# A change to a kernel

A Trainium2 kernel in Tile. Each change is traced through the code before it is run; then its result is given, and at the end why.

## The reference

~~~python
import numpy as np
import jax
import jax.numpy as jnp
def _softmax(x, axis=-1):
    return jax.nn.softmax(x, axis=axis)
def _gelu(x):
    return jax.nn.gelu(x, approximate=True)
def _silu(x):
    return jax.nn.silu(x)
def _sigmoid(x):
    return jax.nn.sigmoid(x)
def _layernorm(x, axis=-1, eps=1e-5):
    m = jnp.mean(x, axis=axis, keepdims=True)
    v = jnp.var(x, axis=axis, keepdims=True)
    return (x - m) / jnp.sqrt(v + eps)
def _scatter_add(tgt, idx, src, axis=0):
    return tgt.at[idx].add(src)
def _segment_sum(src, seg, n):
    return jax.ops.segment_sum(src, seg, n)
kernel_name = 'mk_conv_preact_d2_conv_nchw768_ffd36f'
def setup_inputs(seed: int = 0):
    np.random.seed(seed)
    _w = jnp.asarray
    def _rec_inputs():
        import jax
        import jax.numpy as jnp
        _gk = jax.random.key(seed)
        x = -0.0001538 + 1 * jax.random.normal(jax.random.fold_in(_gk, 1), (8, 768, 32, 32), jnp.float32)
        return x
    x = _rec_inputs()
    def _L0_conv_setup():
        import jax, jax.numpy as jnp
        import numpy as np
        NUM_HEADS = 12
        key = jax.random.key(seed)
        k1, k2, k3 = jax.random.split(key, 3)
        B, C, H, W = (8, 768, 32, 32)
        x = jax.random.normal(k1, (B, C, H, W), dtype=jnp.float32)
        W_qkv = jax.random.normal(k2, (3 * C, C), dtype=jnp.float32) * C ** (-0.5)
        W_proj = jax.random.normal(k3, (C, C), dtype=jnp.float32) * C ** (-0.5)
        b_proj = jnp.zeros((C,), dtype=jnp.float32)
        return {'x': x, 'W_qkv': W_qkv, 'W_proj': W_proj, 'b_proj': b_proj}
    _L0_conv_all = _L0_conv_setup()
    _L0_conv_in = {k: v for k, v in _L0_conv_all.items() if k in ('W_qkv', 'W_proj', 'b_proj', )}
    del _L0_conv_all
    def _L1_conv_setup():
        import jax, jax.numpy as jnp
        import numpy as np
        K = 7
        PAD = K // 2
        EPS = 1e-12
        def _offsets():
            offs = []
            offs += [(i, i) for i in range(K)]
            offs += [(i, K // 2) for i in range(K)]
            offs += [(i, K - 1 - i) for i in range(K)]
            offs += [(K // 2, i) for i in range(K)]
            return offs
        key = jax.random.key(seed)
        k1, k2, k3 = jax.random.split(key, 3)
        B, C, H, W = (8, 768, 64, 64)
        OUT_C = 768
        feature = jax.random.normal(k1, (B, C, H, W), dtype=jnp.float32)
        conv_w = jax.random.normal(k2, (OUT_C, C + 4 * K), dtype=jnp.float32) * 0.02
        conv_b = jax.random.normal(k3, (OUT_C,), dtype=jnp.float32) * 0.02
        return {'feature': feature, 'conv_w': conv_w, 'conv_b': conv_b}
    _L1_conv_all = _L1_conv_setup()
    _L1_conv_in = {k: v for k, v in _L1_conv_all.items() if k in ('conv_w', 'conv_b', )}
    del _L1_conv_all
    return {
        "x": x,
        "L0_conv_W_qkv": _L0_conv_in["W_qkv"],
        "L0_conv_W_proj": _L0_conv_in["W_proj"],
        "L0_conv_b_proj": _L0_conv_in["b_proj"],
        "L1_conv_conv_w": _L1_conv_in["conv_w"],
        "L1_conv_conv_b": _L1_conv_in["conv_b"],
    }
def reference(x, L0_conv_W_qkv, L0_conv_W_proj, L0_conv_b_proj, L1_conv_conv_w, L1_conv_conv_b):
    import jax
    import jax.numpy as jnp
    def _L0_conv_ref(x, W_qkv, W_proj, b_proj):
        import jax, jax.numpy as jnp
        import numpy as np
        NUM_HEADS = 12
        B, C, H, W = x.shape
        N = H * W
        nh = NUM_HEADS
        hd = C // nh
        scale = hd ** (-0.5)
        x_flat = jnp.swapaxes(x.reshape(B, C, N), 1, 2)
        qkv = x_flat @ W_qkv.T
        qkv = qkv.reshape(B, N, 3, nh, hd).transpose(2, 0, 3, 1, 4)
        q, k, v = (qkv[0], qkv[1], qkv[2])
        var_v = jnp.var(v, axis=-1, ddof=1, keepdims=True)
        var_k = jnp.var(k, axis=-1, ddof=1, keepdims=True)
        scores = var_v @ jnp.swapaxes(var_k, -2, -1) * scale
        attn = jax.nn.softmax(scores, axis=-1)
        out = attn @ v
        out = jnp.swapaxes(out, 1, 2).reshape(B, N, C)
        out = out @ W_proj.T + b_proj
        return jnp.swapaxes(out, 1, 2).reshape(B, C, H, W)
    def _L1_conv_ref(feature, conv_w, conv_b):
        import jax, jax.numpy as jnp
        import numpy as np
        K = 7
        PAD = K // 2
        EPS = 1e-12
        def _offsets():
            offs = []
            offs += [(i, i) for i in range(K)]
            offs += [(i, K // 2) for i in range(K)]
            offs += [(i, K - 1 - i) for i in range(K)]
            offs += [(K // 2, i) for i in range(K)]
            return offs
        b, c, h, w = feature.shape
        norm = jnp.sqrt(jnp.sum(feature * feature, axis=1, keepdims=True))
        feat_n = feature / jnp.maximum(norm, EPS)
        feat_pad = jnp.pad(feat_n, ((0, 0), (0, 0), (PAD, PAD), (PAD, PAD)))
        corr = jnp.stack([jnp.sum(feat_pad[:, :, r:h + r, cc:w + cc] * feat_n, axis=1) for r, cc in _offsets()], axis=1)
        x = jnp.concatenate([feature, corr], axis=1)
        out = jnp.einsum('bchw,oc->bohw', x, conv_w) + conv_b[None, :, None, None]
        return out
    def _gn(v, G=32, eps=1e-5):
        B_, C_, H_, W_ = v.shape
        g = v.reshape(B_, G, C_ // G, H_, W_)
        m = jnp.mean(g, axis=(2, 3, 4), keepdims=True)
        s = jnp.var(g, axis=(2, 3, 4), keepdims=True)
        return ((g - m) / jnp.sqrt(s + eps)).reshape(v.shape)
    def _ln_c(v, eps=1e-6):
        m = jnp.mean(v, axis=1, keepdims=True)
        s = jnp.var(v, axis=1, keepdims=True)
        return (v - m) / jnp.sqrt(s + eps)
    def _ln_t(v, eps=1e-5):
        m = jnp.mean(v, axis=-1, keepdims=True)
        s = jnp.var(v, axis=-1, keepdims=True)
        return (v - m) / jnp.sqrt(s + eps)
    def _to_tokens(v):
        B_, C_, H_, W_ = v.shape
        return v.reshape(B_, C_, H_ * W_).transpose(0, 2, 1)
    def _from_tokens(t, like):
        B_, C_, H_, W_ = like.shape
        return t.transpose(0, 2, 1).reshape(B_, C_, H_, W_)
    x = x + _L0_conv_ref(_gn(x), L0_conv_W_qkv, L0_conv_W_proj, L0_conv_b_proj)
    x = x + _L1_conv_ref(_gn(x), L1_conv_conv_w, L1_conv_conv_b)
    return x
~~~

## The kernel

This version passes the check below.

~~~python
import concourse.bass as bass
import concourse.tile as tile
from concourse import bass_isa, mybir
from concourse._compat import with_exitstack
from concourse.masks import make_identity
F32 = mybir.dt.float32
AF = mybir.ActivationFunctionType
ALU = mybir.AluOpType
AX = mybir.AxisListType
PSUM = bass.MemoryType.PSUM
DRAM = bass.MemoryType.DRAM
P = 128
NB, C, H, W = 8, 768, 32, 32
N = H * W
J = C // P
NH, HD = 12, 64
HP = NH // 2
MT = N // P
HF = N // 2
GN_EPS = 1e-5
NORM_EPS2 = 1e-24
STEP = (33, 32, 31, 1)
PAD = 99
WIN = P + PAD
ROW = PAD + N + PAD
NCORR = 28
NROW = 14
CHUNKS = 2
EX = 6
LEAD, TAIL = 12.0, 14.0
NORM_AT = 2
def windows(ap, *dims):
    return bass.AP(tensor=ap.tensor, offset=ap.offset, ap=[list(d) for d in dims])
class Later:
    def __init__(self):
        self.units, self.jobs = 0, []
    def after(self, n, job):
        self.jobs.append((self.units + n, len(self.jobs), job))
    def unit(self):
        self.units += 1
        self._run(self.units)
    def _run(self, until):
        while due := sorted((j for j in self.jobs if j[0] <= until), key=lambda j: j[:2]):
            for j in due:
                self.jobs.remove(j)
                j[2]()
    def flush(self):
        self._run(1 << 30)
@with_exitstack
def two_layers(ctx, tc, x, wkv, wproj, bproj, wconv, wcorr, bconv, out):
    nc = tc.nc
    def pool(name, bufs, **kw):
        return ctx.enter_context(tc.tile_pool(name=name, bufs=bufs, **kw))
    const = pool("const", 1)
    xnpool = pool("xnpool", 1)
    x1pool = pool("x1pool", 1)
    fpool = pool("fpool", 1)
    vopool = pool("vopool", HP)
    o0pool = pool("o0pool", 1)
    wpool = pool("wpool", 2)
    bcpool = pool("bcpool", 4)
    expool = pool("expool", EX)
    rdpool = pool("rdpool", 1)
    junkpool = pool("junkpool", 1)
    wk = pool("wk", 3)
    uvpool = pool("uvpool", 2)
    st = pool("st", 1)
    mm = pool("mm", 3, space=PSUM)
    avp = pool("avp", 2, space=PSUM)
    smp = pool("smp", 1, space=PSUM)
    dpool = pool("dpool", 4, space=DRAM)
    dconst = pool("dconst", 1, space=DRAM)
    ctx.enter_context(tc.manual_schedule())
    later = Later()
    def work(shape, name):
        return wk.tile(shape, F32, tag="wk", name=name)
    def psum(shape, name):
        return mm.tile(shape, F32, tag="mm", name=name)
    def small(name):
        return smp.tile([P, 512], F32, tag="sm", name=name)
    xv = x.rearrange("b (p j) n -> b p j n", j=J)
    ov = out.rearrange("b (p j) n -> b p j n", j=J)
    def load(pl, tag, b):
        t = pl.tile([P, J, N], F32, tag=tag, name=f"{tag}{b}")
        for j in range(J):
            nc.sync.dma_start(out=t[:, j, :], in_=xv[b, :, j, :])
        return t
    kinds = {"k": wkv[:, :, 0:C], "v": wkv[:, :, C : 2 * C], "p": wproj, "c": wconv}
    uses = ["k", "v"]
    for b in range(NB + 1):
        uses += ["c"] * (b > 0) + ["k"] * (b + 1 < NB) + ["p"] * (b < NB) + ["v"] * (b + 1 < NB)
    loaded = []
    def load_weights(engine=None):
        if len(loaded) < len(uses):
            kind = uses[len(loaded)]
            w = wpool.tile([P, J * C], F32, tag="w", name=f"w{kind}{len(loaded)}")
            src = kinds[kind]
            if kind in "kv":
                w3 = w.rearrange("p (j c) -> p j c", j=J)
                for j in range(J):
                    (engine or nc.sync).dma_start(out=w3[:, j, :], in_=src[:, j, :])
            else:
                nc.sync.dma_start(out=w.rearrange("p (a i m) -> p a i m", a=J, i=J), in_=src)
            loaded.append((kind, w))
    used = []
    def weights(kind):
        used.append(kind)
        at, w = loaded[len(used) - 1]
        assert at == kind
        return w.rearrange("p (j c) -> p j c", j=J) if kind in "kv" else w.rearrange("p (a i m) -> p a i m", a=J, i=J)
    xn = load(xnpool, "xn", 0)
    load_weights(nc.scalar)
    load_weights(nc.scalar)
    ident = const.tile([P, P], F32, name="ident")
    make_identity(nc, ident)
    group = const.tile([P, P // 4, 4], F32, name="group")
    nc.gpsimd.memset(group, 0.25)
    for base, sign in ((0, 1), (3, -1)):
        nc.gpsimd.affine_select(
            out=group, in_=group, compare_op=ALU.is_ge, fill=0.0, base=base,
            pattern=[[-4 * sign, P // 4], [0, 4]], channel_multiplier=sign,
        )
    group_m = group.rearrange("p g r -> p (g r)")
    mask = const.tile([P, 4, 3], F32, name="mask")
    nc.gpsimd.memset(mask, 1.0)
    for q in range(0, P, W):
        for line, base, cm in ((0, W - 2, -1), (2, -1, 1), (3, W - 2, -1)):
            nc.gpsimd.affine_select(
                out=mask[q : q + W, line, :], in_=mask[q : q + W, line, :], compare_op=ALU.is_ge,
                fill=0.0, base=base, pattern=[[-1, 3]], channel_multiplier=cm,
            )
    mask_m = mask.rearrange("p l j -> p (l j)")
    neghalf = const.tile([P, 4], F32, name="neghalf")
    nc.gpsimd.memset(neghalf, -0.5)
    wcorr_sb = const.tile([P, J, P], F32, name="wcorr_sb")
    nc.gpsimd.memset(wcorr_sb, 0.0)
    cs = const.tile([P, 2, HF], F32, name="cs")
    nc.gpsimd.memset(cs, 0.0)
    bproj_sb = const.tile([P, J], F32, name="bproj_sb")
    bconv_sb = const.tile([P, J], F32, name="bconv_sb")
    nc.sync.dma_start(out=bproj_sb, in_=bproj)
    nc.sync.dma_start(out=bconv_sb, in_=bconv)
    nc.sync.dma_start(out=wcorr_sb[0:NCORR, :, :], in_=wcorr)
    rows = [dconst.tile([NROW, ROW], F32, name=f"rows{i}") for i in range(2)]
    zero = work([NROW, 2 * PAD], "zero")
    nc.vector.memset(zero, 0.0)
    for r in rows:
        nc.sync.dma_start(out=r[:, 0:PAD], in_=zero[:, 0:PAD])
        nc.sync.dma_start(out=r[:, PAD + N : ROW], in_=zero[:, PAD : 2 * PAD])
    def gn_tile(name):
        return st.tile([P, 2 * J, 6], F32, tag="bn", bufs=2, name=name)
    def gn_stats(bn, t, j, hf):
        nc.vector.bn_stats(out=bn[:, 2 * j + hf, :], in_=t[:, j, hf * HF : (hf + 1) * HF])
    class Norm:
        def __init__(self, bn, name):
            self.name = name
            self.mv = st.tile([P, 2], F32, tag="mv", bufs=2, name=f"mv{name}")
            nc.vector.bn_aggr(out=self.mv, in_=bn)
        def means(self):
            name, mv = self.name, self.mv
            pm = small(f"pm{name}")
            nc.tensor.matmul(pm[:, 0:1], lhsT=group_m, rhs=mv[:, 0:1], start=True, stop=True)
            self.mean = st.tile([P, 1], F32, tag="mean", bufs=2, name=f"mean{name}")
            nc.vector.tensor_copy(self.mean, pm[:, 0:1])
            d = st.tile([P, 1], F32, tag="d", name=f"d{name}")
            nc.vector.tensor_tensor(d, mv[:, 0:1], self.mean, ALU.subtract)
            self.e = st.tile([P, 1], F32, tag="e", bufs=2, name=f"e{name}")
            nc.vector.scalar_tensor_tensor(self.e, d, d, mv[:, 1:2], ALU.mult, ALU.add)
        def spreads(self):
            name = self.name
            pv = small(f"pv{name}")
            nc.tensor.matmul(pv[:, 0:1], lhsT=group_m, rhs=self.e, start=True, stop=True)
            ve = st.tile([P, 1], F32, tag="ve", name=f"ve{name}")
            nc.vector.tensor_scalar(ve, pv[:, 0:1], GN_EPS, None, ALU.add)
            self.rstd = st.tile([P, 1], F32, tag="rstd", bufs=2, name=f"rstd{name}")
            nc.gpsimd.tensor_tensor(self.rstd, ve, neghalf[:, 0:1], ALU.pow)
        def apply(self, to, src):
            for j in range(J):
                nc.vector.tensor_scalar(to[:, j, :], src[:, j, :], self.mean, self.rstd, ALU.subtract, ALU.mult)
    def first_norm(b, xn):
        bn = gn_tile(f"bn1_{b}")
        for j in range(J):
            for hf in range(2):
                gn_stats(bn, xn, j, hf)
        norm = Norm(bn, f"a{b}")
        later.after(1, norm.means)
        later.after(2, norm.spreads)
        later.after(3, lambda: norm.apply(xn, xn))
    def head_m2(bn, m2, name):
        n = bn.shape[1]
        d = st.tile([P, 48], F32, tag="hd", name=f"hd{name}")
        s = st.tile([P, 48], F32, tag="hs", name=f"hs{name}")
        nc.vector.tensor_tensor(d[:, :n], bn[:, :, 1], bn[:, :, 4], ALU.subtract)
        nc.vector.tensor_tensor(s[:, :n], bn[:, :, 2], bn[:, :, 5], ALU.add)
        nc.vector.tensor_tensor(d[:, :n], d[:, :n], d[:, :n], ALU.mult)
        nc.vector.scalar_tensor_tensor(m2, d[:, :n], float(HD // 4), s[:, :n], ALU.mult, ALU.add)
    def to_rows(cols, dr, name):
        pt = small(f"pt{name}")
        for q in range(4):
            nc.tensor.transpose(pt[0:NH, q * P : (q + 1) * P], cols[:, q, :], ident)
        rs = work([NH, HF], f"rs{name}")
        nc.vector.tensor_copy(rs, pt[0:NH, :])
        nc.sync.dma_start(out=dr, in_=rs)
    class Keys:
        def __init__(self, b, xn):
            self.b, self.xn = b, xn
            self.km2 = st.tile([P, MT, NH], F32, tag="km2", name=f"km2_{b}")
        def group(self, n):
            t, half = n // 2, n % 2
            b = self.b
            if n == 0:
                self.w = weights("k")
            if n % 8 == 0:
                self.bn = st.tile([P, 4 * NH, 6], F32, tag="hbn", name=f"kbn{b}_{n}")
            ps = psum([P, 384], f"k{b}_{n}")
            for j in range(J):
                nc.tensor.matmul(
                    ps, lhsT=self.xn[:, j, t * P : (t + 1) * P], rhs=self.w[:, j, half * 384 : half * 384 + 384],
                    start=j == 0, stop=j == J - 1,
                )
            for h in range(HP):
                nc.vector.bn_stats(out=self.bn[:, t % 4 * NH + half * HP + h, :], in_=ps[:, h * HD : (h + 1) * HD])
            if n % 8 == 7:
                g = n // 8
                head_m2(self.bn, self.km2[:, 4 * g : 4 * g + 4, :].rearrange("p t h -> p (t h)"), f"k{b}_{g}")
            if n == 2 * MT - 1:
                load_weights()
                self.spread()
        def spread(self):
            b, km2 = self.b, self.km2
            top = st.tile([P, NH], F32, tag="top", name=f"top{b}")
            nc.vector.tensor_reduce(top, km2.rearrange("p t h -> p h t"), AX.X, ALU.max)
            most = st.tile([P, NH], F32, tag="most", name=f"most{b}")
            nc.gpsimd.partition_all_reduce(most, top, P, bass_isa.ReduceOp.max)
            self.dr = dpool.tile([NH, N], F32, tag="keys", name=f"dk{b}")
            later.after(1, lambda: self.finish(most))
        def finish(self, most):
            b = self.b
            nk = self.nk = st.tile([P, MT, NH], F32, tag="nk", bufs=2, name=f"nk{b}")
            for t in range(MT):
                nc.vector.tensor_tensor(nk[:, t, :], self.km2[:, t, :], most, ALU.subtract)
            nc.vector.tensor_scalar(nk, nk, HD ** -0.5 / (HD - 1) ** 2, None, ALU.mult)
            for g in range(2):
                later.after(1 + g, lambda g=g: to_rows(
                    nk[:, 4 * g : 4 * g + 4, :], self.dr[:, g * HF : (g + 1) * HF], f"nk{b}_{g}"
                ))
    class Values:
        def __init__(self, b, xn):
            self.b, self.xn = b, xn
            self.vt = [vopool.tile([P, MT, 2, HD], F32, tag="vo", name=f"v{b}_{hp}") for hp in range(HP)]
            self.dr = dpool.tile([NH, N], F32, tag="spread", name=f"dr{b}")
            self.m2 = st.tile([P, MT, NH], F32, tag="vm2", name=f"vm2_{b}")
        def group(self, n):
            t, half = n // 2, n % 2
            b, vt = self.b, self.vt
            if n == 0:
                self.w = weights("v")
            if n % 8 == 0:
                self.bn = st.tile([P, 4 * NH, 6], F32, tag="hbn", name=f"vbn{b}_{n}")
            ps = psum([P, 384], f"v{b}_{n}")
            for j in range(J):
                nc.tensor.matmul(
                    ps, lhsT=self.xn[:, j, t * P : (t + 1) * P], rhs=self.w[:, j, half * 384 : half * 384 + 384],
                    start=j == 0, stop=j == J - 1,
                )
            for i in range(3):
                hp = 3 * half + i
                nc.scalar.copy(vt[hp][:, t, :, :], ps[:, i * P : (i + 1) * P].rearrange("p (e d) -> p e d", e=2))
                for e in range(2):
                    nc.vector.bn_stats(out=self.bn[:, t % 4 * NH + 2 * hp + e, :], in_=vt[hp][:, t, e, :])
            if n % 8 == 7:
                g = n // 8
                m2 = self.m2[:, 4 * g : 4 * g + 4, :]
                head_m2(self.bn, m2.rearrange("p t h -> p (t h)"), f"v{b}_{g}")
                later.after(1, lambda: to_rows(m2, self.dr[:, g * HF : (g + 1) * HF], f"vm{b}_{g}"))
            if n == 2 * MT - 1:
                load_weights()
    class Pair:
        def __init__(self, b, hp, keys, values, ot):
            self.b, self.hp, self.nk, self.vt, self.m2, self.ot = b, hp, keys.nk, values.vt[hp], values.m2, ot
            self.bk, self.bc = [self.rows(r, n) for r, n in ((keys.dr, "bk"), (values.dr, "bc"))]
            self.av = avp.tile([P, 2, HF], F32, tag="av", name=f"av{b}_{hp}")
            self.sums = st.tile([P, 2, MT], F32, tag="sums", bufs=2, name=f"sums{b}_{hp}")
        def rows(self, dram, name):
            out = []
            for e in range(2):
                h = 2 * self.hp + e
                bc = bcpool.tile([P, N], F32, tag="bc", name=f"{name}{self.b}_{h}")
                nc.sync.dma_start(out=bc, in_=windows(dram[h : h + 1, :], (0, P), (1, N)))
                out.append(bc)
            return out
        def tokens(self, ts):
            b, hp = self.b, self.hp
            for t in ts:
                exs = []
                for e in range(2):
                    h = 2 * hp + e
                    ex = expool.tile([P, N], F32, tag="ex", name=f"ex{b}_{h}_{t}")
                    nc.scalar.activation(ex, self.bc[e], AF.Exp, scale=self.nk[:, t, h : h + 1])
                    exs.append(ex)
                for e in range(2):
                    h = 2 * hp + e
                    junk = junkpool.tile([P, N], mybir.dt.bfloat16, tag="junk", name=f"junk{b}_{h}_{t}")
                    nc.scalar.activation(
                        junk, self.bk[e], AF.Exp, scale=self.m2[:, t, h : h + 1], accum_out=self.sums[:, e, t : t + 1]
                    )
                for hf in range(2):
                    for e in range(2):
                        nc.tensor.matmul(
                            self.av[e * HD : (e + 1) * HD, hf, :], lhsT=self.vt[:, t, e, :],
                            rhs=exs[e][:, hf * HF : (hf + 1) * HF], start=t == 0, stop=t == MT - 1,
                        )
        def invert(self):
            self.inv = st.tile([P, 2 * MT], F32, tag="inv", bufs=2, name=f"inv{self.b}_{self.hp}")
            nc.vector.reciprocal(self.inv, self.sums.rearrange("p e t -> p (e t)"))
        def spread(self):
            b, hp = self.b, self.hp
            pt = small(f"it{b}_{hp}")
            nc.tensor.transpose(pt[0 : 2 * MT, 0:P], self.inv, ident)
            row = work([2 * MT, P], f"ir{b}_{hp}")
            nc.vector.tensor_copy(row, pt[0 : 2 * MT, 0:P])
            dr = dpool.tile([2 * MT, P], F32, tag="inv", name=f"di{b}_{hp}")
            nc.sync.dma_start(out=dr, in_=row)
            self.rd = rdpool.tile([P, N], F32, tag="rd", name=f"rd{b}_{hp}")
            for e in range(2):
                nc.sync.dma_start(
                    out=self.rd[e * HD : (e + 1) * HD, :], in_=windows(dr[e * MT : e * MT + 1, :], (0, HD), (1, N))
                )
        def finish(self):
            for hf in range(2):
                at = slice(hf * HF, (hf + 1) * HF)
                nc.vector.tensor_tensor(self.ot[:, at], self.av[:, hf, :], self.rd[:, at], ALU.mult)
    class Project:
        def __init__(self, b, ots, x1):
            self.b, self.ots, self.x1 = b, ots, x1
            self.bn = gn_tile(f"bn2_{b}")
        def group(self, n):
            hf, i = n // J, n % J
            if n == 0:
                self.w = weights("p")
            ps = psum([P, HF], f"pr{self.b}_{n}")
            for hp in range(HP):
                nc.tensor.matmul(
                    ps, lhsT=self.w[:, hp, i, :], rhs=self.ots[hp][:, hf * HF : (hf + 1) * HF],
                    start=hp == 0, stop=hp == HP - 1,
                )
            to = self.x1[:, i, hf * HF : (hf + 1) * HF]
            nc.vector.scalar_tensor_tensor(to, ps, bproj_sb[:, i : i + 1], to, ALU.add, ALU.add)
            gn_stats(self.bn, self.x1, i, hf)
            if n == 2 * J - 1:
                load_weights()
    class Corr:
        def __init__(self, b, f):
            self.b, self.f = b, f
        def gram(self, t):
            b, f = self.b, self.f
            if t % 4 == 0:
                self.dd = st.tile([P, 4, NROW - 1], F32, tag="dd", bufs=2, name=f"dd{b}_{t}")
            n = min(WIN, N - t * P)
            ps = psum([P, WIN], f"gr{b}_{t}")
            for j in range(J):
                nc.tensor.matmul(
                    ps[:, :n], lhsT=f[:, j, t * P : (t + 1) * P], rhs=f[:, j, t * P : t * P + n],
                    start=j == 0, stop=j == J - 1,
                )
            if n < WIN:
                nc.vector.memset(ps[:, n:WIN], 0.0)
            for k, o in enumerate([0] + [s * j for s in STEP for j in (1, 2, 3)]):
                sc = st.tile([P, P], F32, tag="sc", name=f"sc{b}_{t}_{k}")
                nc.vector.tensor_tensor_reduce(
                    out=sc, in0=ps[:, o : o + P], in1=ident, scale=1.0, scalar=0.0,
                    op0=ALU.mult, op1=ALU.add, accum_out=self.dd[:, t % 4, k : k + 1],
                )
            if t % 4 == 3:
                self.scale(t // 4, self.dd)
        def scale(self, hf, dd):
            b = self.b
            m = st.tile([P, 4], F32, tag="m", name=f"m{b}_{hf}")
            nc.vector.tensor_scalar(m, dd[:, :, 0], NORM_EPS2, None, ALU.max)
            rn = st.tile([P, 4], F32, tag="rn", name=f"rn{b}_{hf}")
            nc.gpsimd.tensor_tensor(rn, m, neghalf, ALU.pow)
            def columns():
                dn = st.tile([P, 4, NROW], F32, tag="dn", bufs=2, name=f"dn{b}_{hf}")
                nc.vector.tensor_copy(dn[:, :, 0], rn)
                nc.vector.tensor_tensor(dn[:, :, 13], dd[:, :, 0], rn, ALU.mult)
                for q in range(4):
                    nc.vector.scalar_tensor_tensor(
                        dn[:, q, 1:13], dd[:, q, 1:13], rn[:, q : q + 1], mask_m, ALU.mult, ALU.mult
                    )
                later.after(1, lambda: to_dram(dn))
            def to_dram(dn):
                pt = small(f"ct{b}_{hf}")
                for q in range(4):
                    nc.tensor.transpose(pt[0:NROW, q * P : (q + 1) * P], dn[:, q, :], ident)
                cr = work([NROW, HF], f"cr{b}_{hf}")
                nc.vector.tensor_copy(cr, pt[0:NROW, :])
                nc.sync.dma_start(out=rows[b % 2][:, PAD + hf * HF : PAD + (hf + 1) * HF], in_=cr)
                if hf == 1:
                    self.gather()
            later.after(1, columns)
        def gather(self, hf=0):
            b, r = self.b, rows[self.b % 2]
            at = PAD + hf * HF
            u, v = [uvpool.tile([NCORR, HF], F32, tag="uv", name=f"{n}{b}_{hf}") for n in "uv"]
            nc.sync.dma_start(out=u[0:12, :], in_=r[1:13, at : at + HF])
            nc.sync.dma_start(out=v[12:28, :], in_=windows(r[0:1, at:], (0, 16), (1, HF)))
            nc.sync.dma_start(out=u[24:28, :], in_=windows(r[13:14, at:], (0, 4), (1, HF)))
            for line, s in enumerate(STEP):
                k = 3 * line
                nc.sync.dma_start(out=v[k : k + 3, :], in_=windows(r[0:1, at + s :], (s, 3), (1, HF)))
                nc.sync.dma_start(
                    out=u[12 + k : 15 + k, :], in_=windows(r[1 + k : 2 + k, at - s :], (ROW - s, 3), (1, HF))
                )
            def product():
                nc.vector.tensor_tensor(cs[0:NCORR, hf, :], u, v, ALU.mult)
                if hf == 0:
                    self.gather(1)
            later.after(2, product)
    class Conv:
        def __init__(self, b, f, x1):
            self.b, self.f, self.x1 = b, f, x1
        def group(self, n):
            hf, i = n // J, n % J
            at = slice(hf * HF, (hf + 1) * HF)
            if n == 0:
                self.w = weights("c")
            ps = psum([P, HF], f"cv{self.b}_{n}")
            for j in range(J):
                nc.tensor.matmul(ps, lhsT=self.w[:, j, i, :], rhs=self.f[:, j, at], start=j == 0, stop=False)
            nc.tensor.matmul(ps, lhsT=wcorr_sb[:, i, :], rhs=cs[:, hf, :], start=False, stop=True)
            to = self.x1[:, i, at]
            nc.vector.scalar_tensor_tensor(to, ps, bconv_sb[:, i : i + 1], to, ALU.add, ALU.add)
            if i == J - 1:
                nc.sync.dma_start(out=ov[self.b, :, :, at], in_=self.x1[:, :, at])
            if n == 2 * J - 1:
                load_weights()
    def run(units):
        for u in units:
            u()
            later.unit()
    first_norm(0, xn)
    later.flush()
    x1 = load(x1pool, "x1", 0)
    keys = Keys(0, xn)
    run([lambda n=n: keys.group(n) for n in range(2 * MT)])
    values = Values(0, xn)
    run([lambda n=n: values.group(n) for n in range(2 * MT)])
    f = None
    for b in range(NB + 1):
        rest, mine, ots = [], [], []
        normed = b + 1 >= NB
        if b:
            corr = Corr(b - 1, f)
            rest += [(2.3, lambda t=t: corr.gram(t)) for t in range(MT)]
            conv = Conv(b - 1, f, x1)
            rest += [(6.0, lambda n=n: conv.group(n)) for n in range(2 * J)]
        if b + 1 < NB:
            xn = load(xnpool, "xn", b + 1)
            next_keys = Keys(b + 1, xn)
            for n in range(2 * MT):
                def key_unit(n=n):
                    next_keys.group(n)
                rest.append((3.9, key_unit))
        if b < NB:
            for hp in range(HP):
                if hp == 0:
                    ots.append(o0pool.tile([P, N], F32, tag="o0", name=f"o0_{b}"))
                else:
                    ots.append(values.vt[hp - 1].rearrange("p t r d -> p (t r d)"))
                for c in range(CHUNKS):
                    mine.append((hp, c))
        total = sum(w for w, _ in rest)
        lead, tail = (LEAD, TAIL) if b else (0.0, TAIL)
        done = 0.0
        def is_normed():
            nonlocal normed
            normed = True
        def others(until):
            nonlocal done
            while rest and done < until and (normed or rest[0][1].__name__ != "key_unit"):
                w, u = rest.pop(0)
                run([u])
                done += w
        others(lead)
        for k, (hp, c) in enumerate(mine):
            if c == 0:
                pair = Pair(b, hp, keys, values, ots[hp])
            per = MT // CHUNKS
            run([lambda: pair.tokens(range(c * per, (c + 1) * per))])
            if c == CHUNKS - 1:
                pair.invert()
                later.after(1, pair.spread)
                later.after(3, pair.finish)
            if not normed and k == NORM_AT:
                first_norm(b + 1, xn)
                later.after(3, is_normed)
            others(lead + (k + 1) * max(0.0, total - lead - tail) / len(mine))
        others(1e9)
        later.flush()
        if b:
            x1 = load(x1pool, "x1", b) if b < NB else None
        if b < NB:
            project = Project(b, ots, x1)
            run([lambda n=n: project.group(n) for n in range(2 * J)])
            norm = Norm(project.bn, f"b{b}")
            later.after(1, norm.means)
            later.after(2, norm.spreads)
            f = fpool.tile([P, J, N], F32, tag="f", name=f"f{b}")
            later.after(3, lambda: norm.apply(f, x1))
            if b + 1 < NB:
                keys = next_keys
                values = Values(b + 1, xn)
                run([lambda n=n: values.group(n) for n in range(2 * MT)])
            else:
                later.flush()
def kernel(**inputs):
    import numpy as _np
    import concourse.bacc as _bacc
    from concourse.bass_utils import run_bass_kernel_spmd as _run
    a = {k: _np.asarray(v) for k, v in inputs.items()}
    lines, ahead = range(4), range(1, 4)
    order = [7 * l + 3 + j for l in lines for j in ahead]
    order += [7 * l + 3 - j for l in lines for j in ahead]
    order += [7 * l + 3 for l in lines]
    w = a["L1_conv_conv_w"]
    arrays = {
        "x": a["x"].reshape(NB, C, N),
        "wkv": a["L0_conv_W_qkv"][C:].T.reshape(P, J, 2 * C),
        "wproj": a["L0_conv_W_proj"].reshape(P, J, HP, P).transpose(3, 2, 1, 0),
        "bproj": a["L0_conv_b_proj"].reshape(P, J),
        "wconv": w[:, :C].reshape(P, J, P, J).transpose(2, 3, 1, 0),
        "wcorr": w[:, C:][:, order].reshape(P, J, NCORR).transpose(2, 1, 0),
        "bconv": a["L1_conv_conv_b"].reshape(P, J),
    }
    arrays = {f"in_{k}_dram": _np.ascontiguousarray(v) for k, v in arrays.items()}
    nc = _bacc.Bacc("TRN2", target_bir_lowering=False, num_devices=1)
    args = [
        nc.dram_tensor(k, v.shape, mybir.dt.from_np(v.dtype), kind="ExternalInput").ap() for k, v in arrays.items()
    ]
    args.append(nc.dram_tensor("out_0_dram", (NB, C, N), F32, kind="ExternalOutput").ap())
    with tile.TileContext(nc) as tc:
        two_layers(tc, *args)
    r = _run(nc, [arrays], core_ids=[0])
    return r.results[0]["out_0_dram"].reshape(NB, C, H, W)
~~~

## The check

Each version is built for the chip and then run in the instruction-level simulator with its race detector on. The run must end, and the outputs must be finite and agree with the reference within bounds. A version can fail by a data race, a semaphore race, a deadlock, NaN or inf, wrong values, a read of memory that it has not written, or a refusal by the build. The simulator fills memory that was never written with NaN and refuses most reads of bytes that still belong to an earlier tile. Tile gives a tile its slot at its first write; tiles of one tag take their slots in the order in which the code first writes them, while other ready work may be reordered; a deadlock over slots is found when the kernel is built.

## Change 1, to the kernel above

~~~diff
--- before.py
+++ after.py
@@ -28,24 +28,25 @@
 CHUNKS = 2
 EX = 6
 LEAD, TAIL = 12.0, 14.0
-NORM_AT = 2
+NORM_AT = 1
 def windows(ap, *dims):
     return bass.AP(tensor=ap.tensor, offset=ap.offset, ap=[list(d) for d in dims])
 class Later:
     def __init__(self):
-        self.units, self.jobs = 0, []
-    def after(self, n, job):
-        self.jobs.append((self.units + n, len(self.jobs), job))
-    def unit(self):
-        self.units += 1
-        self._run(self.units)
-    def _run(self, until):
-        while due := sorted((j for j in self.jobs if j[0] <= until), key=lambda j: j[:2]):
-            for j in due:
-                self.jobs.remove(j)
-                j[2]()
+        self.now, self.count, self.jobs = 0.0, 0, []
+    def after(self, us, job):
+        self.count += 1
+        self.jobs.append((self.now + us, self.count, job))
+    def pass_time(self, us):
+        until = self.now + us
+        while due := [j for j in self.jobs if j[0] <= until]:
+            j = min(due, key=lambda j: j[:2])
+            self.jobs.remove(j)
+            self.now = max(self.now, j[0])
+            j[2]()
+        self.now = until
     def flush(self):
-        self._run(1 << 30)
+        self.pass_time(1e6)
 @with_exitstack
 def two_layers(ctx, tc, x, wkv, wproj, bproj, wconv, wcorr, bconv, out):
     nc = tc.nc
@@ -72,6 +73,7 @@
     dconst = pool("dconst", 1, space=DRAM)
     ctx.enter_context(tc.manual_schedule())
     later = Later()
+    ready = set()
     def work(shape, name):
         return wk.tile(shape, F32, tag="wk", name=name)
     def psum(shape, name):
@@ -183,9 +185,12 @@
             for hf in range(2):
                 gn_stats(bn, xn, j, hf)
         norm = Norm(bn, f"a{b}")
-        later.after(1, norm.means)
-        later.after(2, norm.spreads)
-        later.after(3, lambda: norm.apply(xn, xn))
+        later.after(3.0, norm.means)
+        later.after(6.0, norm.spreads)
+        def apply():
+            norm.apply(xn, xn)
+            ready.add(("xn", b))
+        later.after(8.0, apply)
     def head_m2(bn, m2, name):
         n = bn.shape[1]
         d = st.tile([P, 48], F32, tag="hd", name=f"hd{name}")
@@ -233,7 +238,7 @@
             most = st.tile([P, NH], F32, tag="most", name=f"most{b}")
             nc.gpsimd.partition_all_reduce(most, top, P, bass_isa.ReduceOp.max)
             self.dr = dpool.tile([NH, N], F32, tag="keys", name=f"dk{b}")
-            later.after(1, lambda: self.finish(most))
+            later.after(3.0, lambda: self.finish(most))
         def finish(self, most):
             b = self.b
             nk = self.nk = st.tile([P, MT, NH], F32, tag="nk", bufs=2, name=f"nk{b}")
@@ -241,7 +246,7 @@
                 nc.vector.tensor_tensor(nk[:, t, :], self.km2[:, t, :], most, ALU.subtract)
             nc.vector.tensor_scalar(nk, nk, HD ** -0.5 / (HD - 1) ** 2, None, ALU.mult)
             for g in range(2):
-                later.after(1 + g, lambda g=g: to_rows(
+                later.after(3.0 + 2 * g, lambda g=g: to_rows(
                     nk[:, 4 * g : 4 * g + 4, :], self.dr[:, g * HF : (g + 1) * HF], f"nk{b}_{g}"
                 ))
     class Values:
@@ -272,7 +277,7 @@
                 g = n // 8
                 m2 = self.m2[:, 4 * g : 4 * g + 4, :]
                 head_m2(self.bn, m2.rearrange("p t h -> p (t h)"), f"v{b}_{g}")
-                later.after(1, lambda: to_rows(m2, self.dr[:, g * HF : (g + 1) * HF], f"vm{b}_{g}"))
+                later.after(4.0, lambda: to_rows(m2, self.dr[:, g * HF : (g + 1) * HF], f"vm{b}_{g}"))
             if n == 2 * MT - 1:
                 load_weights()
     class Pair:
@@ -387,7 +392,7 @@
                     nc.vector.scalar_tensor_tensor(
                         dn[:, q, 1:13], dd[:, q, 1:13], rn[:, q : q + 1], mask_m, ALU.mult, ALU.mult
                     )
-                later.after(1, lambda: to_dram(dn))
+                later.after(3.0, lambda: to_dram(dn))
             def to_dram(dn):
                 pt = small(f"ct{b}_{hf}")
                 for q in range(4):
@@ -397,7 +402,7 @@
                 nc.sync.dma_start(out=rows[b % 2][:, PAD + hf * HF : PAD + (hf + 1) * HF], in_=cr)
                 if hf == 1:
                     self.gather()
-            later.after(1, columns)
+            later.after(2.5, columns)
         def gather(self, hf=0):
             b, r = self.b, rows[self.b % 2]
             at = PAD + hf * HF
@@ -413,9 +418,10 @@
                 )
             def product():
                 nc.vector.tensor_tensor(cs[0:NCORR, hf, :], u, v, ALU.mult)
+                ready.add(("cs", b, hf))
                 if hf == 0:
                     self.gather(1)
-            later.after(2, product)
+            later.after(6.0, product)
     class Conv:
         def __init__(self, b, f, x1):
             self.b, self.f, self.x1 = b, f, x1
@@ -434,83 +440,80 @@
                 nc.sync.dma_start(out=ov[self.b, :, :, at], in_=self.x1[:, :, at])
             if n == 2 * J - 1:
                 load_weights()
-    def run(units):
+    def run(us, units):
         for u in units:
             u()
-            later.unit()
+            later.pass_time(us)
     first_norm(0, xn)
     later.flush()
     x1 = load(x1pool, "x1", 0)
     keys = Keys(0, xn)
-    run([lambda n=n: keys.group(n) for n in range(2 * MT)])
+    run(3.9, [lambda n=n: keys.group(n) for n in range(2 * MT)])
     values = Values(0, xn)
-    run([lambda n=n: values.group(n) for n in range(2 * MT)])
+    run(3.9, [lambda n=n: values.group(n) for n in range(2 * MT)])
     f = None
     for b in range(NB + 1):
-        rest, mine, ots = [], [], []
-        normed = b + 1 >= NB
+        rest, runs, ots = [], [], []
         if b:
             corr = Corr(b - 1, f)
-            rest += [(2.3, lambda t=t: corr.gram(t)) for t in range(MT)]
+            rest += [(2.3, None, lambda t=t: corr.gram(t)) for t in range(MT)]
             conv = Conv(b - 1, f, x1)
-            rest += [(6.0, lambda n=n: conv.group(n)) for n in range(2 * J)]
+            rest += [(6.0, ("cs", b - 1, n // J), lambda n=n: conv.group(n)) for n in range(2 * J)]
         if b + 1 < NB:
             xn = load(xnpool, "xn", b + 1)
             next_keys = Keys(b + 1, xn)
-            for n in range(2 * MT):
-                def key_unit(n=n):
-                    next_keys.group(n)
-                rest.append((3.9, key_unit))
+            rest += [(3.9, ("xn", b + 1), lambda n=n: next_keys.group(n)) for n in range(2 * MT)]
         if b < NB:
             for hp in range(HP):
                 if hp == 0:
                     ots.append(o0pool.tile([P, N], F32, tag="o0", name=f"o0_{b}"))
                 else:
                     ots.append(values.vt[hp - 1].rearrange("p t r d -> p (t r d)"))
-                for c in range(CHUNKS):
-                    mine.append((hp, c))
-        total = sum(w for w, _ in rest)
-        lead, tail = (LEAD, TAIL) if b else (0.0, TAIL)
+                runs += [(hp, c) for c in range(CHUNKS)]
+        total = sum(r[0] for r in rest)
+        lead = LEAD if b else 0.0
         done = 0.0
-        def is_normed():
-            nonlocal normed
-            normed = True
         def others(until):
             nonlocal done
-            while rest and done < until and (normed or rest[0][1].__name__ != "key_unit"):
-                w, u = rest.pop(0)
-                run([u])
-                done += w
+            while rest and done < until:
+                n = next((n for n, r in enumerate(rest) if r[1] is None or r[1] in ready), None)
+                if n is None:
+                    return
+                us, _, unit = rest.pop(n)
+                run(us, [unit])
+                done += us
         others(lead)
-        for k, (hp, c) in enumerate(mine):
+        for k, (hp, c) in enumerate(runs):
             if c == 0:
                 pair = Pair(b, hp, keys, values, ots[hp])
             per = MT // CHUNKS
-            run([lambda: pair.tokens(range(c * per, (c + 1) * per))])
+            run(0.93 * 2 * per, [lambda: pair.tokens(range(c * per, (c + 1) * per))])
             if c == CHUNKS - 1:
                 pair.invert()
-                later.after(1, pair.spread)
-                later.after(3, pair.finish)
-            if not normed and k == NORM_AT:
+                later.after(3.0, pair.spread)
+                later.after(9.0, pair.finish)
+            if k == NORM_AT and b + 1 < NB:
                 first_norm(b + 1, xn)
-                later.after(3, is_normed)
-            others(lead + (k + 1) * max(0.0, total - lead - tail) / len(mine))
-        others(1e9)
+            others(lead + (k + 1) * max(0.0, total - lead - TAIL) / len(runs))
+        while rest:
+            others(1e9)
+            if rest:
+                later.pass_time(1.0)
         later.flush()
         if b:
             x1 = load(x1pool, "x1", b) if b < NB else None
         if b < NB:
             project = Project(b, ots, x1)
-            run([lambda n=n: project.group(n) for n in range(2 * J)])
+            run(5.2, [lambda n=n: project.group(n) for n in range(2 * J)])
             norm = Norm(project.bn, f"b{b}")
-            later.after(1, norm.means)
-            later.after(2, norm.spreads)
+            later.after(3.0, norm.means)
+            later.after(6.0, norm.spreads)
             f = fpool.tile([P, J, N], F32, tag="f", name=f"f{b}")
-            later.after(3, lambda: norm.apply(f, x1))
+            later.after(8.0, lambda: norm.apply(f, x1))
             if b + 1 < NB:
                 keys = next_keys
                 values = Values(b + 1, xn)
-                run([lambda n=n: values.group(n) for n in range(2 * MT)])
+                run(3.9, [lambda n=n: values.group(n) for n in range(2 * MT)])
             else:
                 later.flush()
 def kernel(**inputs):
~~~

### Trace

1. The diff, hunk by hunk.
 - `NORM_AT = 2` becomes 1: the in-place normalisation of `xn` for batch b+1 is queued one chunk earlier.
 - `Later` counts microseconds instead of units. `pass_time(us)` runs the jobs due up to `now + us`, and `flush` passes 1e6.
 - `ready = set()` is new and gates units.
 - `first_norm` uses delays 3, 6 and 8 and adds `("xn", b)`. It touches the tags bn, mv, mean, d, e, ve, rstd, sm.
 - `Keys` uses 3.0 for `finish`, then 3.0 and 5.0 for `to_rows` into the DRAM tag "keys".
 - `Values` uses 4.0 for `to_rows` into the DRAM tag "spread".
 - `Corr` uses 2.5, 3.0 and 6.0 and adds `("cs", b, hf)`.
 - The main loop charges 3.9, 2.3, 6.0, 5.2 or 7.44 us per unit. `others` picks the first ready entry of `rest`, and `Pair` uses 3.0 and 9.0.

2. `pass_time` itself. `until` is fixed on entry. A due job sets `now` to its own time, so a job that it queues counts from there and runs in the same call if it falls within `until`. Ties go to `count`. The mechanism is consistent. A job queued at time T with delay d runs only once the charges after T sum to at least d.

3. Could the out-of-order choice in `others` break `assert at == kind` in `weights`? For b = 1 `uses` holds c, k, p, v, so the convolution must start before the keys.
 - Lead 12 runs six grams (13.8). Total is 18.4 + 72 + 62.4 = 152.8, so the limit grows by (152.8 - 26) / 12 = 10.57 per chunk.
 - After chunk 0 the limit is 22.57. Grams 6 and 7 run. Call the start of gram 7 time T. Its `scale` queues `columns` at T+2.5, `to_dram` at T+5.5 and the half-0 product at T+11.5. Nothing else is ready, so `others` returns.
 - After chunk 1 the clock is T+9.74. `first_norm` is queued, and `xn` becomes ready at T+17.74.
 - After chunk 2 the clock is T+17.18. `("cs", 0, 0)` is ready and `xn` is not, so conv unit 0 takes "c". By the next choice both other flags are set, and conv entries stand first in the list.
 The order c, k holds; later middle batches repeat these numbers. At b = 0 there is no "c", and at b = 7 and 8 no "k". The assertion is met.

4. Is `cs` read before it is written? Conv half hf is gated by `("cs", b-1, hf)`, added right after the `tensor_tensor` into `cs[0:NCORR, hf, :]`. Batch b uses fresh flags, and the keys wait for `("xn", b+1)`, added after `norm.apply(xn, xn)`. Both reads follow their writes in the code.

5. Slots of `av` (2), `rd` (1) and `inv` (2). `pair.finish` falls 9.0 after `invert`. The next pair charges 7.44 twice, so `finish` runs no later than its second chunk, before the second-next pair writes `av`. The next `spread` is at least 17.88 after this `invert`, past the read of `rd`. The last pair is covered by `later.flush()` before `Project`. No slot cycle appears here.

6. The delayed rows of values. `Values.group` says at `n % 8 == 7`: `later.after(4.0, lambda: to_rows(m2, self.dr[:, g * HF : (g + 1) * HF], ...))`.
 - At n = 7, g = 0: eight more units of 3.9 follow, so columns 0..511 of `dr` are written during the same run.
 - At n = 15, g = 1: the job is set for T+4.0. The unit is the last, and `run(3.9, ...)` then passes only to T+3.9. The job for columns 512..1023 stays queued, 0.1 us short.
 Who runs it, and is that before the first reader?

7. The reader is `Pair.rows`, called from `Pair.__init__`. `nc.sync.dma_start(out=bc, in_=windows(dram[h : h + 1, :], (0, P), (1, N)))` takes all 1024 columns of rows h.
 - For b >= 1, `others(lead)` with lead 12 runs a gram first and charges 2.3. The queued job falls due inside it, ahead of `Pair`. That covers batches 1 to 7.
 - For b = 0, `lead = LEAD if b else 0.0` gives 0.0. `others(0.0)` tests `done < until`, which is 0.0 < 0.0, and runs nothing. Between the values run and `pair = Pair(0, 0, ...)` there are only `load`, `Keys(1, xn)` and tile calls, none of which passes time.
 The DMA for heads 0 and 1 is therefore issued in the code before any write of `dr0[:, 512:1024]`.

8. Does Tile's dependency tracking repair that? It follows the order in which accesses are written. The earlier write covers only columns 0..511, so the read of the other half has no producer. The later `to_rows`, emitted during the charge of 7.44 after chunk 0, becomes a write after a read. It is ordered, so this is no race, but the data comes too late. `dr0` is the first tile of tag "spread" in `dpool`, so nobody wrote those bytes earlier.

9. Could the old code have had the same hole? It queued this job with `later.after(1, ...)`, and `later.unit()` after unit 15 ran it at once. The change opened the gap.

10. Consequence. `bc` for heads 0 and 1 holds unwritten DRAM contents in columns 512..1023. `nc.scalar.activation(ex, self.bc[e], AF.Exp, scale=...)` applies exp to them, and the matmuls carry them into `av` half 1. The Trainium skill's formula `func(scale * in + bias)` gives no path that would mask such input. NaN would spread into batch 0's output.

11. The keys side. `Keys(0)` queues `finish` at +3, then rows at +6 and +8, and 62.4 us of values units follow. Its `dr` is complete before `Pair(0, 0)`. Later keys end before `later.flush()`. Only the values rows are short.

12. `f` and the second norm. `norm.apply(f, x1)` at +8 falls in the values run of 62.4 us, before the grams. At b = 7 the `else: later.flush()` covers it.

13. Weighing. The fault in steps 6 to 8 is certain: 3.9 < 4.0, and a lead of 0.0 at b = 0. What is met first is a DMA read of the half of `dr0` that nothing has written; the NaN that follows in `ex` is its effect. Which of the two the simulator reports is the remaining doubt. The forecast is a read of never-written memory at the first pair of batch 0.

Verdict before the run: it reads memory that it has not written, or goes out of bounds (chance of passing: 4 in 100).

### Result

The version produced NaN or inf.

~~~text
NonfiniteError: dr0_468 has 65536 nan elements, 50%
~~~

## Trying a fix

Steps 6 to 8 found this fault. The message's `dr0_468` is `dr0`; 65536 is 128 × 512, half of the 128 × 1024 elements that `windows` reads for one head. The repair is to bring the 4.0 delay inside the last unit's 3.9 charge.

~~~diff
--- before.py
+++ after.py
@@ -278,5 +278,5 @@
                 m2 = self.m2[:, 4 * g : 4 * g + 4, :]
                 head_m2(self.bn, m2.rearrange("p t h -> p (t h)"), f"v{b}_{g}")
-                later.after(4.0, lambda: to_rows(m2, self.dr[:, g * HF : (g + 1) * HF], f"vm{b}_{g}"))
+                later.after(3.0, lambda: to_rows(m2, self.dr[:, g * HF : (g + 1) * HF], f"vm{b}_{g}"))
             if n == 2 * MT - 1:
                 load_weights()
~~~

At 3.0 the job queued by unit 15 falls due inside that unit's own 3.9 charge, so both halves of `dr0` are written in the code before `Pair(0, 0)` reads them, with 0.9 to spare. No tile or slot is added. The `sm` and `wk` tiles are written and read within each job, so the new tie with `norm.means` at 3.0 is harmless. The remaining risk is a fault that the early NaN hid, such as the order of weights or slots in later batches. Chance of passing: 92 in 100.

The patched version passed the check.

The pass confirms that the shorter delay puts both halves of `dr0` ahead of their readers; the patched version was not run on a chip. This cures the fault, adds no wait beyond the one that the read needs, and takes back only 1.0 us of one delay. The guarantee still rests on 3.0 < 3.9; a `later.flush()` before batch 0's first `Pair` would also mend it. The forecast's "new tie with `norm.means` at 3.0" is false: the first rows job is queued 7 × 3.9 = 27.3 us into the values run.

## Why change 1 failed

The rule that decides the case comes from the code and step 8: a reader traced before its writer has no producer to wait for, so the DMA into `bc` does not wait for the later `to_rows`. The passing kernel used `later.after(1, ...)`, which `later.unit()` ran straight after the last group.

A chip would be harmed: the same order would copy stale DRAM into `bc` (not run).

The trace in hindsight. Steps 6 to 8 decided it, and they hold. The recounts of steps 3 and 5 agree: 152.8 total, 10.57 per chunk, T+9.74 and T+17.18, 17.88 from an `invert` to the next pair's `spread`. Step 13 left open whether the unwritten read or the NaN would be reported, and its forecast and the verdict chose the wrong one: they named a read of never-written memory, and the check reported NaN or inf. The message reports NaN on the DRAM tile itself, before step 10's `exp` and matmuls; how far the NaN would spread was not shown. No second fault was named. The pass of the patched version bears out the closures on `weights`, `cs`, `av` and `rd`, whose lines the repair leaves alone.

To carry over. When deferred jobs move from step counts to time delays, compare each delay with the charge remaining before its first reader, especially after a loop's last unit and in the first batch, where a lead may be zero.
